# A change to a kernel

A Trainium2 kernel in raw Bass. Each change is traced through the code before it is run; then its result is given, and at the end why.

## The inputs

The reference program's inputs, by name, type and shape:

~~~text
x: float32 [4, 512, 256]
itok_B_34_63: int32 [4]
fside_Bx16xSxS_0: float32 [4, 16, 512, 512]
condB_gatescore: float32 [4]
mask_Bx1xSxS_bk0: bool [4, 1, 512, 512]
L0_cond_W_ada: float32 [256, 512]
L0_cond_b_ada: float32 [512]
L0_cond_Wq: float32 [256, 256]
L0_cond_bq: float32 [256]
L0_cond_Wk: float32 [256, 256]
L0_cond_bk: float32 [256]
L0_cond_Wv: float32 [256, 256]
L0_cond_bv: float32 [256]
L0_cond_Wo: float32 [256, 256]
L0_cond_bo: float32 [256]
L0_cond_W1: float32 [256, 1024]
L0_cond_b1: float32 [1024]
L0_cond_W2: float32 [1024, 256]
L0_cond_b2: float32 [256]
L0_cond_g2: float32 [256]
L0_cond_beta2: float32 [256]
L1_cond_Wq: float32 [256, 256]
L1_cond_bq: float32 [256]
L1_cond_Wk: float32 [256, 256]
L1_cond_bk: float32 [256]
L1_cond_Wv: float32 [256, 256]
L1_cond_bv: float32 [256]
L1_cond_Wo: float32 [256, 256]
L1_cond_bo: float32 [256]
L1_cond_W1: float32 [256, 1024]
L1_cond_b1: float32 [1024]
L1_cond_W2: float32 [1024, 256]
L1_cond_b2: float32 [256]
L1_cond_gamma1: float32 [256]
L1_cond_beta1: float32 [256]
L1_cond_gamma2: float32 [256]
L1_cond_beta2: float32 [256]
~~~

## The kernel

This version passes the check below. Parts that the changes do not touch are left out, as marked.

~~~python
import math
from collections import namedtuple
from contextlib import ExitStack
import numpy as np
import concourse.bass as bass
from concourse import mybir
F32 = mybir.dt.float32
BF16 = mybir.dt.bfloat16
U8 = mybir.dt.uint8
I32 = mybir.dt.int32
ALU = mybir.AluOpType
ACT = mybir.ActivationFunctionType
AX_X = mybir.AxisListType.X
P = 128
B, S, D = 4, 512, 256
H, DH, F = 16, 16, 1024
T = S // P
C = D // P
FC = F // P
G = 4
NG = H // G
QW = 32
PARTS = 3
VW = DH + 1
Q_ROLE = [0, 0, 1, 0, 2, 1]
K_ROLE = [0, 1, 0, 2, 0, 1]
ROLES = len(Q_ROLE)
ROWS = DH * ROLES
SHIFT = ROWS + PARTS
QSCALE = DH ** -0.5
EPS = 1e-5
BIG = 1e37
GELU_K = 1.702
NUM_STEPS, RESCALE = 100.0, 4000.0
ROUND = 12582912.0
TWO_PI_HI, TWO_PI_MID = 6.28125, 0.0019350051879882812
TWO_PI_LO = float(2 * np.pi - TWO_PI_HI - TWO_PI_MID)
PI_IN = 3.1415925
ATT = [(0, 0), (0, 1), (1, 0), (0, 2), (1, 1), (0, 3), (1, 2), (1, 3)]
STEPS = H * T
CHUNKS = 3
E_TILES = {0: STEPS, 1: H * CHUNKS}
PV_TILES = {0: 2 * H, 1: H}
RING = 12
AHEAD = 3
MASK_AHEAD = 6
LAG = 8
Y_SLOTS = 4 * (H + LAG)
KEEP = 6
P1_AT = {0: 0, 3: 512, 1: 640, 2: 1024}
P1 = 1280
CHUNK_TILES = [(0,), (3, 1), (2,)]
LAST = 10 ** 6
NORMS = [(0, 0, 0), (0, 1, 0), (0, 0, 1), (1, 0, 0), (0, 1, 1), (0, 2, 0), (1, 0, 1), (1, 1, 0), (0, 2, 1), (0, 3, 0),
         (1, 1, 1), (1, 2, 0), (0, 3, 1), (1, 3, 0), (1, 2, 1), (1, 3, 1)]
Plan = namedtuple("Plan", "tail turn out late ln2 t2 ffn f1 step f2 per early g1 g_step g2 g_per pre ln ada t1 qk qk_by v",
                  defaults=(None,) * 23)
PLANS = {
    ("start", 0): Plan(pre=(0, 0), ln=0, ada=0, t1=2, qk=4, qk_by=2, v=(12, 14)),
    ("X", -1): Plan(pre=(0, 1), ln=2, ada=6, t1=12, qk=14, qk_by=2),
    ("X", 0): Plan(tail=(0, 0), turn=5, out=(9, 10), late=(0, 1, (3, 4)), ln2=13, t2=19,
                   ffn=(0, 0), f1=(20, 21, 23, 24, 26, 27, 29, 30), step=0, f2=(33, 40), per=2.5,
                   pre=(1, 0), ln=48, t1=54, qk=56, qk_by=2, v=(64, 66)),
    ("Y", 0): Plan(tail=(0, 1), turn=5, out=(9, 10), ln2=13, t2=20,
                   pre=(0, 2), ln=22, ada=22, t1=30, qk=33, qk_by=3, v=(46, 48)),
    ("X", 1): Plan(tail=(1, 0), turn=4, out=(9, 12), ln2=15, t2=28,
                   ffn=(0, 1), f1=(1, 3, 5, 7, 10, 13, 15, 17), step=1, f2=(19, 29), per=2,
                   pre=(1, 1), ln=38, t1=44, qk=46, qk_by=2, v=(54, 56)),
    ("Y", 1): Plan(tail=(0, 2), turn=5, out=(9, 12), ln2=15, t2=32,
                   ffn=(1, 0), f1=(1, 3, 5, 7, 10, 13, 15, 17), step=1, f2=(20, 33), per=1.5,
                   pre=(0, 3), ln=22, ada=19, t1=45, qk=49, qk_by=4, v=(66, 70)),
    ("X", 2): Plan(tail=(1, 1), turn=4, out=(9, 12), ln2=15, t2=28,
                   ffn=(0, 2), f1=(1, 3, 5, 7, 10, 13, 15, 17), step=1, f2=(19, 29), per=2,
                   pre=(1, 2), ln=38, t1=44, qk=46, qk_by=2, v=(54, 56)),
    ("Y", 2): Plan(tail=(0, 3), turn=5, out=(9, 12), ln2=15, t2=28,
                   ffn=(1, 1), f1=(1, 3, 5, 7, 10, 13, 15, 17), step=1, f2=(19, 29), per=2,
                   early=(0, 3), g1=(38, 40, 41, 43, 44, 46, 47, 49), g_step=0, g2=(52, 59), g_per=2.5,
                   pre=(1, 3), ln=67, t1=73, qk=75, qk_by=2),
    ("Y", 3): Plan(tail=(1, 2), turn=5, out=(9, 10), late=(1, 3, (3, 4)), ln2=13, t2=19,
                   ffn=(1, 2), f1=(20, 21, 23, 24, 26, 27, 29, 30), step=0, f2=(33, 48), per=1.2),
    ("end", 3): Plan(tail=(1, 3), turn=1, out=(5, 6), ln2=9, t2=15,
                     ffn=(1, 3), f1=(17, 18, 19, 20, 21, 22, 23, 24), step=0, f2=(30, 40), per=2),
}
def bank_starts():
    for at in PLANS.values():
        starts = []
        if at.late:
            starts += [(at.late[2][i], 0, (*at.late[:2], "V", i, "v")) for i in range(2)]
        if at.tail:
            starts += [(at.out[i], 0, (*at.tail, "O", i, "v")) for i in range(2)]
        if at.t2 is not None:
            starts += [(at.t2, 1, (*at.tail, "T2", c, "a")) for c in range(C)]
        if at.ffn:
            starts += [(at.f1[f], 2, (*at.ffn, "F1", f, "va"[at.ffn[0]])) for f in range(FC)]
            starts += [(at.f2[i], 2, (*at.ffn, "F2", i, "v")) for i in range(2)]
        if at.early:
            starts += [(at.g1[f], 3, (*at.early, "F1", f, "va"[at.early[0]])) for f in range(FC)]
            starts += [(at.g2[i], 3, (*at.early, "F2", i, "v")) for i in range(2)]
        if at.pre:
            if at.ada is not None:
                starts += [(at.ada, 4, (*at.pre, "ada", 0, "a"))]
            starts += [(at.t1, 4, (*at.pre, "T1", c, "a")) for c in range(C)]
            starts += [(at.qk + i * at.qk_by, 4, (*at.pre, "QK", i, "v")) for i in range(2 * C)]
            if at.v:
                starts += [(at.v[i], 4, (*at.pre, "V", i, "v")) for i in range(2)]
        starts.sort(key=lambda start: (math.ceil(start[0]), start[1]))
        yield from (key for _, _, key in starts)
PHASES = [key for key in PLANS if key[0] in "XY"]
BANKS = list(bank_starts())
BANK_NO = {key[:4]: n for n, key in enumerate(BANKS)}
def place(l, b):
    return ATT.index((l, b))
def s_no(l, b, i):
    return STEPS * place(l, b) + i
def e_no(l, b, i):
    return sum(E_TILES[k] for k, _ in ATT[:place(l, b)]) + i
def pv_no(l, b, i):
    return sum(PV_TILES[k] for k, _ in ATT[:place(l, b)]) + i
def group_no(l, b, g):
    return NG * place(l, b) + g
def emptied(n):
    return sum(key[4] == BANKS[n][4] for key in BANKS[:n + 1])
def tile_of(s):
    part, j = s // (2 * G), s % (2 * G) // 2
    return part // 2 * G + j, part % 2 * 2 + s % 2
def masked_by_vector(b, s):
    return b == 0 and s % 4 == 1
def masks(b, s, vector):
    return sum(masked_by_vector(c, i) == vector for c in range(b + 1) for i in range(s + 1 if c == b else STEPS))
def shifted_by_vector(s):
    return s % 8 == 3
def shifts(b, s):
    same = [shifted_by_vector(i) == shifted_by_vector(s) for i in range(STEPS)]
    return b * sum(same) + sum(same[:s + 1])
def projected_before(ffn):
    n = 0
    for at in PLANS.values():
        if ffn in (at.ffn, at.early):
            return n
        n += at.pre is not None
def w_loads(n):
    return sum(i == 0 or ATT[i][0] != ATT[i - 1][0] for i in range(n + 1))
class Stream:
    def __init__(self, work):
        self.work = work
        self.due = next(work, None)
    def upto(self, slot):
        while self.due is not None and self.due <= slot:
            self.due = next(self.work, None)
def all_upto(streams, slot):
    for stream in streams:
        stream.upto(slot)
def the_rest(streams, slot):
    for s in range(slot, slot + 40):
        all_upto(streams, s)
    all_upto(streams, LAST)
def two_layers(nc, a, out):
    freqs = np.exp(np.arange(P, dtype=np.float32) * np.float32(-np.log(10000.0) / (P - 1)))
    freq_table = nc.inline_tensor(freqs.astype(np.float32).reshape(P, 1))
    freq_dram = freq_table.ap()
    bias_dram = a["fside_Bx16xSxS_0"].rearrange("b h (t p) k -> (b h) t p k", p=P)
    x_dram = a["x"].rearrange("b (t p) d -> b p t d", p=P)
    out_dram = out.rearrange("b (t p) d -> b p t d", p=P)
    mask_dram = a["mask_Bx1xSxS_bk0"].rearrange("b o (t p) k -> (b o) p t k", p=P)
    par = [{k.removeprefix(f"L{l}_cond_"): v for k, v in a.items() if k.startswith(f"L{l}_")} for l in range(2)]
    VECTORS = [(0, "bq", C), (0, "bk", C), (1, "bq", C), (1, "bk", C), (0, "b1", FC), (0, "g2", C), (0, "beta2", C),
               (1, "b1", FC), (1, "gamma2", C), (1, "beta2", C), (1, "gamma1", C), (1, "beta1", C)]
    N_COLS = sum(n for _, _, n in VECTORS)
    ROW_AT = {v[:2]: sum(n for _, _, n in VECTORS[:i]) for i, v in enumerate(VECTORS)}
    N_SWAPPED = 4 * C
    COL_AT = {v: at + (N_COLS if v[1] in ("bq", "bk") else 0) for v, at in ROW_AT.items()}
    GAMMA2 = ["g2", "gamma2"]
    with ExitStack() as ctx:
        def sb(name, shape, dt=F32):
            return ctx.enter_context(nc.sbuf_tensor(name, shape, dt))
        def ps(name, shape, dt=F32):
            return ctx.enter_context(nc.psum_tensor(name, shape, dt))
        def sem(name):
            return ctx.enter_context(nc.semaphore(name))
        wq, wk, wv, wo = ([sb(f"{n}{l}", [P, C, D]) for l in range(2)] for n in ("wq", "wk", "wv", "wo"))
        w1 = sb("w1", [P, C, F])
        w2 = sb("w2", [P, FC, D])
        cols = sb("cols", [P, N_COLS + N_SWAPPED])
        b1k = sb("b1k", [P, FC])
        bv_all, bo_all, b2_all = ([sb(f"{n}{l}", [P, D]) for l in range(2)] for n in ("bv_all", "bo_all", "b2_all"))
        gate = sb("gate", [P, B])
        ada4 = sb("ada4", [B, 2 * D])
        ada = sb("ada", [P, 2 * D])
        ident = sb("ident", [P, P])
        ident_b = sb("ident_b", [P, P], BF16)
        later = sb("later", [P, S], BF16)
        freq = sb("freq", [P, 1])
        step_i = sb("step_i", [P, B], I32)
        mask_neg = sb("mask_neg", [P, T, S], BF16)
        mask_row = sb("mask_row", [P, 3, T])
        res = [sb(f"res{b}", [P, T, D]) for b in range(B)]
        x1 = sb("x1", [P, T, D])
        xh = sb("xh", [P, T, D])
        hT, hT2 = (sb(n, [P, C, S]) for n in ("hT", "hT2"))
        stats = sb("stats", [P, T, 6])
        mv = sb("mv", [P, T, 2])
        var_eps, rstd, neg_half = (sb(n, [P, T]) for n in ("var_eps", "rstd", "neg_half"))
        craw = sb("craw", [P, S])
        ctxn = sb("ctxn", [P, T, P])
        ctxd = sb("ctxd", [P, C, S])
        inv_sum = sb("inv_sum", [P, T, G])
        q6 = sb("q6", [P, H, S], BF16)
        k6 = sb("k6", [P, H, S], BF16)
        vx = [sb(f"vx{l}", [P, T, VW * H + QW - VW]) for l in range(2)]
        tiles = sb("tiles", [P, RING, S])
        rmax = [sb(f"rmax{l}", [P, STEPS]) for l in range(2)]
        rneg = sb("rneg", [P, 2, G * T])
        mparts = sb("mparts", [P, 2, PARTS, G * T], BF16)
        mT = sb("mT", [PARTS * G * T, 2, P], BF16)
        prob = sb("prob", [P, G * T * S + 256])
        work = sb("work", [P, 4096])
        mask_u8 = sb("mask_u8", [P, T, S], U8)
        junk = sb("junk", [P, 2, S], BF16)
        prob0 = prob[:, 0:G * T * S].rearrange("p (x g k q) -> p x g k q", x=2, g=G, k=T)
        prob1 = prob[:, 0:KEEP * P1].rearrange("p (s n) -> p s n", n=P1)
        gT = work[:, :].rearrange("p (f n) -> p f n", f=FC)
        rem = work[:, 0:1024].rearrange("p (x n) -> p x n", x=2)
        part = work[:, 1024:4096].bitcast(BF16).rearrange("p (c x w n) -> p c x w n", c=C, x=2, w=PARTS)
        raw = [res[B - 1 - l][:, :, :].rearrange("p (x c) d -> p x c d", x=2) for l in range(2)]
        wada = prob[:, 0:1024].rearrange("p (c n) -> p c n", c=C)
        bada = prob[0:B, 1024:1536]
        emb = prob[:, 1536:1600].rearrange("p (i x b) -> p i x b", i=8, x=2)
        vec = prob[0:N_COLS, 1664:1792]
        swapped = prob[0:N_SWAPPED, 1792:1920]
        psS = ps("psS", [P, 2, S])
        psE = ps("psE", [P, 2, S])
        psC = ps("psC", [P, S])
        psM = ps("psM", [P, S])
        psD = ps("psD", [P, 2, S])
        def col(l, name, i):
            at = COL_AT[l, name] + i
            return cols[:, at:at + 1]
        def tile(b, s):
            return tiles[:, (b * STEPS + s) % RING, :]
        ada_in, vec_in, rows_in, made, embed, embed_act = (sem(n) for n in (
            "ada_in", "vec_in", "rows_in", "made", "embed", "embed_act"))
        step_in, ones_set, turned_vec = sem("step_in"), sem("ones_set"), sem("turned_vec")
        ada_filled, ada_ready, ada4_ready, cols_filled, cols_ready, small_ready = (sem(n) for n in (
            "ada_filled", "ada_ready", "ada4_ready", "cols_filled", "cols_ready", "small_ready"))
        qk_in, w_in, wo_in = ([sem(f"{n}{l}") for l in range(2)] for n in ("qk_in", "w_in", "wo_in"))
        w1_in, w2_in, wq_scaled = sem("w1_in"), sem("w2_in"), sem("wq_scaled")
        x_in, mask_in, mask_ready = [sem(f"x_in{b}") for b in range(B)], sem("mask_in"), sem("mask_ready")
# ... lines 248 to 260 left out
        N_ADA, N_VEC, N_ROWS = 16 * 2, 16 * len(VECTORS), 16 * 7
        N_MADE, N_EMBED, N_SMALL = 7, 15, 3
        N_ROLES = 16 * 2 * ROLES
        def wait_bank(eng, l, b, kind, i):
            eng.wait_ge(d_filled, BANK_NO[l, b, kind, i] + 1)
        def wait_emptied(eng, l, b, kind, i):
            n = BANK_NO[l, b, kind, i]
            eng.wait_ge(drained_a if BANKS[n][4] == "a" else drained_v, emptied(n))
        def wait_shifted(eng, b, s):
            eng.wait_ge(shifted_v if shifted_by_vector(s) else shifted_a, shifts(b, s))
# ... lines 271 to 273 left out
            def load_tile(n):
                if n >= RING:
                    sp.wait_ge(e_filled, e_no(0, (n - RING) // STEPS, (n - RING) % STEPS) + 1)
                h, t = tile_of(n % STEPS)
                sp.dma_start(tiles[:, n % RING, :], bias_dram[n // STEPS * H + h, t]).then_inc(tile_in[n % RING], 16)
            def load_x(b):
                sp.dma_start(res[b][:, :, :], x_dram[b]).then_inc(x_in[b], 16)
            def load_mask(b):
                if b:
                    sp.wait_ge(mask_ready, b)
                sp.dma_start(mask_u8[:, :, :], mask_dram[b]).then_inc(mask_in, 16)
            def load_w1(n):
                if n >= len(ATT) or (n and ATT[n][0] == ATT[n - 1][0]):
                    return
                if n:
                    wait_bank(sp, *ATT[n - 1], "F1", FC - 1)
                sp.dma_start(w1[:, :, :], par[ATT[n][0]]["W1"].rearrange("(c p) n -> p c n", p=P)).then_inc(w1_in, 16)
            def load_w2(n):
                if n >= len(ATT) or (n and ATT[n][0] == ATT[n - 1][0]):
                    return
                if n:
                    wait_bank(sp, *ATT[n - 1], "F2", 1)
                sp.dma_start(w2[:, :, :], par[ATT[n][0]]["W2"].rearrange("(c p) n -> p c n", p=P)).then_inc(w2_in, 16)
            def to_roles(l, b, c):
                sp.wait_ge(parts_ready, 4 * place(l, b) + 2 * c + 2)
                if place(l, b):
                    pl, pb = ATT[place(l, b) - 1]
                    if pl:
                        sp.wait_ge(e_filled, e_no(1, pb, CHUNKS * H // C * (c + 1)))
                    else:
                        sp.wait_ge(s_filled, s_no(0, pb, STEPS // C * (c + 1)))
                for x, (dst, roles) in enumerate(((q6, Q_ROLE), (k6, K_ROLE))):
                    for r, w in enumerate(roles):
                        sp.dma_start(dst[r * DH:(r + 1) * DH, c * H // C:(c + 1) * H // C, :], part[:, c, x, w, :]).then_inc(roles_in[c], 16)
            def max_rows(b, g):
                sp.wait_ge(m_drained, b * NG + g + 1)
                for w in range(PARTS):
                    sp.dma_start(q6[ROWS + w:ROWS + w + 1, g * G:(g + 1) * G, :], mT[w * G * T:(w + 1) * G * T, g % 2, :]).then_inc(m_rows, 16)
            def store(b):
                sp.wait_ge(y_ready, 2 * (b + 1))
                sp.dma_start(out_dram[b], x1[:, :, :]).then_inc(y_out, 16)
            def row_all(v, n):
                return v.rearrange("(a n) -> a n", a=1).to_broadcast([P, n])
            def load_w(l, dst, name, landed):
                sp.dma_start(dst[:, :, :], par[l][name].rearrange("(c p) n -> p c n", p=P)).then_inc(landed, 16)
            def load_raw(l):
                for x, name in enumerate(("Wq", "Wk")):
                    sp.dma_start(raw[l][:, x, :, :], par[l][name].rearrange("(c p) n -> p c n", p=P)).then_inc(qk_in[l], 16)
# ... lines 322 to 365 left out
            def in_x(b):
                at = PLANS["X", b]
                yield at.f1[-1] + 3
                load_w1(place(*at.ffn) + 1)
                yield at.f2[1] + 2 * FC / at.per + 2
                load_w2(place(*at.ffn) + 1)
                yield at.qk + at.qk_by + 4
                to_roles(*at.pre, 0)
                yield STEPS
                to_roles(*at.pre, 1)
# ... lines 376 to 412 left out
        def _(pool):
# ... lines 414 to 423 left out
            def swap_columns(l):
                pool.wait_ge(qk_in[l], 16 * 2)
                for x, (w, scale) in enumerate(((wq, QSCALE), (wk, 1.0))):
                    pool.tensor_scalar(w[l][:, :, :].rearrange("p c (n d h) -> p (c n) d h", n=C, d=DH),
                                       raw[l][:, x, :, :].rearrange("p c (n h d) -> p (c n) d h", n=C, d=DH),
                                       scale, None, ALU.mult).then_inc(wq_scaled, 1)
            def add_mask(b, s):
                if masked_by_vector(b, s):
                    return
                n = b * STEPS + s
                if s == 0:
                    pool.wait_ge(mask_ready, b + 1)
                pool.wait_ge(tile_in[n % RING], 16 * (n // RING + 1))
                pool.tensor_tensor(tile(b, s), tile(b, s), mask_neg[:, tile_of(s)[1], :], ALU.add).then_inc(masked_p, 1)
            def inv_std(l, b, which):
                n = NORMS.index((l, b, which))
                pool.wait_ge(stats_ready, n + 1)
                pool.tensor_tensor(rstd[:, :], var_eps[:, :], neg_half[:, :], ALU.pow).then_inc(rstd_ready, 1)
            def add_row(dst, src, row, done):
                pool.tensor_tensor(dst[:, :, :], src[:, :, :], row[:, :].unsqueeze(1).to_broadcast([P, T, D]), ALU.add).then_inc(done, 1)
            def add_bo(b):
                pool.wait_ge(rows_in, N_ROWS)
                wait_bank(pool, 0, b, "T1", C - 1)
                add_row(res[b], res[b], bo_all[0], bo_added)
            def add_b2(b):
                pool.wait_ge(norm_ready, T * (NORMS.index((0, b, 1)) + 1))
                add_row(res[b], res[b], b2_all[0], b2_added)
            def set_x1(b):
                wait_emptied(pool, 0, b, "F2", 1)
                if b:
                    pool.wait_ge(y_out, 16 * b)
                add_row(x1, res[b], bo_all[1], x1_set)
            def change_x1(b):
                pool.wait_ge(norm_ready, T * (NORMS.index((1, b, 1)) + 1))
                pool.tensor_tensor(x1[:, :, :], x1[:, :, :], res[b][:, :, :], ALU.subtract).then_inc(x1_sub, 1)
                pool.wait_ge(x1_sub, b + 1)
                add_row(x1, x1, b2_all[1], x1_b2)
            def diagonal(b, h):
                pool.wait_ge(e_done, e_no(1, b, CHUNKS * (h + 1)))
                at = h % KEEP * P1
                for blocks in (prob[:, at:at + 2048].rearrange("p (i n) -> p i n", i=2)[:, :, 0:P],
                               prob[:, at + 512:at + 768].rearrange("p (i n) -> p i n", i=2)):
                    pool.affine_select(out=blocks, in_=blocks, compare_op=ALU.is_ge, fill=0.0, base=0,
                                       pattern=[[0, 2], [1, P]], channel_multiplier=-1).then_inc(diagonal_done, 1)
            def second_norm(at):
                if not at.tail:
                    return
                l, b = at.tail
                yield at.ln2 + 2
                inv_std(l, b, 1)
                yield at.ln2 + 6
                if l:
                    change_x1(b)
                else:
                    add_b2(b)
            def projections(at):
                if not at.pre:
                    return
                l, b = at.pre
                yield at.ln + 2
                inv_std(l, b, 0)
                if not l:
                    yield at.t1 + 2
                    add_bo(b)
            def streams(at):
                return [Stream(second_norm(at)), Stream(projections(at))]
            pool.wait_ge(made, N_MADE)
            swap_columns(0)
            for t in (vx[0], vx[1]):
                pool.memset(t[:, :, :], 1.0).then_inc(ones_set, 1)
            inv_std(0, 0, 0)
            for s in range(MASK_AHEAD):
                add_mask(0, s)
            add_bo(0)
            pool.wait_ge(bo_added, 1)
            pool.memset(k6[ROWS:SHIFT, :, :], 1.0).then_inc(ones_set, 1)
            pool.wait_ge(ones_set, 3)
            swap_columns(1)
            for kind, b in PHASES:
                dense = streams(PLANS[kind, b])
                if kind == "X":
                    for s in range(STEPS):
                        if s + MASK_AHEAD < STEPS:
                            add_mask(b + 1, s + MASK_AHEAD)
                        all_upto(dense, s)
                    the_rest(dense, STEPS)
                    if b < 0:
                        for s in range(MASK_AHEAD):
                            add_mask(1, s)
                else:
                    for slot in range(Y_SLOTS):
                        u, i = divmod(slot, 4)
                        if u >= LAG and i == 3:
                            diagonal(b, u - LAG)
                        all_upto(dense, slot)
                    the_rest(dense, Y_SLOTS)
                    set_x1(b)
                    if b + 2 < B:
                        for s in range(MASK_AHEAD):
                            add_mask(b + 2, s)
            dense = streams(PLANS["end", B - 1])
            the_rest(dense, 0)
        @block.scalar
        def _(act):
            act.wait_ge(embed, N_EMBED)
            act.activation(emb[:, 4, :, :], emb[:, 3, :, :], ACT.Sin).then_inc(embed_act, 1)
            act.wait_ge(embed_act, 1)
            act.activation(emb[:, 5, :, :], emb[:, 4, :, :], ACT.Exp, scale=-1.0).then_inc(embed_act, 1)
            def from_max(b, s):
                if shifted_by_vector(s):
                    return
                act.wait_ge(s_drained, s_no(0, b, s) + 1)
                act.activation(tile(b, s), tile(b, s), ACT.Identity, scale=-1.0, bias=rmax[0][:, s:s + 1]).then_inc(shifted_a, 1)
            def exp0(b, s):
                part_no, j = s // (2 * G), s % (2 * G) // 2
                if s % (2 * G) == 0:
                    same = part_no >= 2 or b == 1
                    act.wait_ge(pv_done, pv_no(0, b, T * (part_no - 1)) if same else pv_no(0, b, 0))
                act.wait_ge(e_filled, e_no(0, b, s) + 1)
                act.activation(prob0[:, part_no % 2, j, :, s % 2 * P:(s % 2 + 1) * P],
                               psE[:, e_no(0, b, s) % 2, :].rearrange("p (k q) -> p k q", k=T), ACT.Exp, scale=-1.0).then_inc(e_done, 1)
            def exp1(b, h, p):
                if h < KEEP:
                    act.wait_ge(pv_done, pv_no(1, b, 0))
                else:
                    act.wait_ge(pv_done, pv_no(1, b, T * ((h - KEEP) // G + 1)))
                n = e_no(1, b, CHUNKS * h + p)
                act.wait_ge(e_filled, n + 1)
                lo = P1_AT[CHUNK_TILES[p][0]]
                hi = P1_AT[CHUNK_TILES[p][-1]] + S - CHUNK_TILES[p][-1] * P
                act.activation(prob1[:, h % KEEP, lo:hi], psE[:, n % 2, 0:hi - lo], ACT.Exp).then_inc(e_done, 1)
            def keep_context(l, b, g):
                act.wait_ge(pv_done, pv_no(l, b, PV_TILES[l] // NG * (g + 1)))
                if group_no(l, b, g):
                    act.wait_ge(raw_turned, group_no(l, b, g))
                act.activation(craw[:, :], psC[:, :], ACT.Copy).then_inc(raw_ready, 1)
            def keep_channels(l, b, c):
                act.wait_ge(ctx_turned, C * place(l, b) + c + 1)
                if place(l, b):
                    wait_bank(act, *ATT[place(l, b) - 1], "O", 1)
                act.activation(ctxd[:, c, :], psM[:, :], ACT.Copy).then_inc(ctx_ready, 1)
            def max_out(b, g):
                act.wait_ge(m_filled, b * NG + g + 1)
                if b * NG + g >= 2:
                    act.wait_ge(m_rows, 16 * PARTS * (b * NG + g - 1))
                act.activation(mT[:, g % 2, :], psM[:, :].bitcast(BF16)[0:PARTS * G * T, 0:P], ACT.Copy).then_inc(m_drained, 1)
            def keep_turned(l, b, kind):
                for c in range(C):
                    n = BANK_NO[l, b, kind, c]
                    wait_bank(act, l, b, kind, c)
                    if kind == "T2":
                        scale, shift = col(l, GAMMA2[l], c), col(l, "beta2", c)
                    elif l:
                        scale, shift = col(l, "gamma1", c), col(l, "beta1", c)
                    else:
                        scale, shift = 1.0, 0.0
                    dst = hT2 if kind == "T2" else hT
                    act.activation(dst[:, c, :], psD[:, n % 2, :], ACT.Identity, scale=scale, bias=shift).then_inc(drained_a, 1)
            def keep_ada(b):
                n = BANK_NO[0, b, "ada", 0]
                wait_bank(act, 0, b, "ada", 0)
                if b:
                    act.wait_ge(norm_ready, T * (NORMS.index((0, b - 1, 0)) + 1))
                act.activation(ada[:, :], psD[:, n % 2, :], ACT.Copy).then_inc(drained_a, 1)
            def keep_high(l, b, i):
                c, x = divmod(i, 2)
                n = BANK_NO[l, b, "QK", i]
                act.wait_ge(roles_in[c], N_ROLES * place(l, b))
                wait_bank(act, l, b, "QK", i)
                act.activation(part[:, c, x, 0, :], psD[:, n % 2, :], ACT.Identity, bias=col(l, "bk" if x else "bq", c)).then_inc(high_ready, 1)
            def gate0(b, f):
                n = BANK_NO[0, b, "F1", f]
                if f in (2, 5):
                    act.wait_ge(roles_in[f // 5], N_ROLES * projected_before((0, b)))
                wait_bank(act, 0, b, "F1", f)
                act.activation(gT[:, f, :], psD[:, n % 2, :], ACT.Tanh, scale=GELU_K / 2, bias=b1k[:, f:f + 1]).then_inc(sig_ready, 1)
            def gelu1(b, f):
                n = BANK_NO[1, b, "F1", f]
                if f in (2, 5):
                    act.wait_ge(roles_in[f // 5], N_ROLES * projected_before((1, b)))
                wait_bank(act, 1, b, "F1", f)
                act.activation(gT[:, f, :], psD[:, n % 2, :], ACT.Gelu, bias=col(1, "b1", f)).then_inc(drained_a, 1)
            def tail(at):
                if not at.tail:
                    return
                l, b = at.tail
                yield at.turn - 1
                keep_context(l, b, NG - 1)
                yield at.turn + 3
                keep_channels(l, b, 1)
            def second_norm(at):
                if not at.tail:
                    return
                yield at.t2 + 1
                keep_turned(*at.tail, "T2")
            def feed_forward(which, f1, step):
                for f in range(FC if which else 0):
                    l, b = which
                    yield f1[f] + step + 1
                    if l:
                        gelu1(b, f)
                    else:
                        gate0(b, f)
            def projections(at):
                if not at.pre:
                    return
                l, b = at.pre
                if not l:
                    yield at.ada + 1
                    keep_ada(b)
                yield at.t1 + 1
                keep_turned(l, b, "T1")
                for i in range(2 * C):
                    yield at.qk + i * at.qk_by + 1
                    keep_high(l, b, i)
            def streams(at):
                return [Stream(tail(at)), Stream(second_norm(at)), Stream(feed_forward(at.ffn, at.f1, at.step)),
                        Stream(feed_forward(at.early, at.g1, at.g_step)), Stream(projections(at))]
            def phase_x(b, dense):
                for s in range(AHEAD - 1):
                    from_max(b + 1, s)
                for s in range(STEPS):
                    if s + AHEAD - 1 < STEPS:
                        from_max(b + 1, s + AHEAD - 1)
                    exp0(b + 1, s)
                    g = s // (4 * G) - 1
                    if g >= 0 and s % (4 * G) == 5:
                        keep_context(0, b + 1, g)
                    if s == 2 * 4 * G + 11:
                        keep_channels(0, b + 1, 0)
                    all_upto(dense, s)
                the_rest(dense, STEPS)
            def phase_y(b, dense):
                for slot in range(Y_SLOTS):
                    u, i = divmod(slot, 4)
                    if u >= LAG and i < CHUNKS:
                        exp1(b, u - LAG, i)
                    if i == 0 and u % G == 1 and G < u <= H + 1:
                        max_out(b, u // G - 1)
                    if i == 0 and u >= LAG + G and (u - LAG) % G == 1 and (u - LAG) // G - 1 < NG - 1:
                        keep_context(1, b, (u - LAG) // G - 1)
                    if slot == 4 * (LAG + 2 * G + 3):
                        keep_channels(1, b, 0)
                    all_upto(dense, slot)
                the_rest(dense, Y_SLOTS)
            act.wait_ge(small_ready, N_SMALL)
            keep_ada(0)
            keep_turned(0, 0, "T1")
            for i in range(2 * C):
                keep_high(0, 0, i)
            for kind, b in PHASES:
                dense = streams(PLANS[kind, b])
                if kind == "X":
                    phase_x(b, dense)
                else:
                    phase_y(b, dense)
            the_rest(streams(PLANS["end", B - 1]), 0)
        @block.tensor
        def _(pe):
            m_last = []
            n_begun = 0
            def bank(l, b, kind, i):
                nonlocal n_begun
                n = BANK_NO[l, b, kind, i]
                assert n == n_begun, (BANKS[n], BANKS[n_begun])
                n_begun += 1
                if n >= 2:
                    wait_emptied(pe, *BANKS[n - 2][:4])
                return psD[:, n % 2, :]
            def m_bank(freed, value):
                if m_last:
                    pe.wait_ge(*m_last.pop())
                m_last.append((freed, value))
                return psM[:, :]
            def transposed(l, b, kind):
                src = res[b] if (l, kind) == (0, "T1") else xh
                which = kind == "T2"
                dst = [bank(l, b, kind, c) for c in range(C)]
                for t in range(T):
                    pe.wait_ge(norm_ready, T * NORMS.index((l, b, int(which))) + t + 1)
                    for c in range(C):
                        mm = pe.transpose(dst[c][:, t * P:(t + 1) * P], src[:, t, c * P:(c + 1) * P], ident[:, :])
                        if t == T - 1:
                            mm.then_inc(d_filled, 1)
            def ada_rows(b):
                dst = bank(0, b, "ada", 0)
                pe.matmul(dst, ident[0:B, b:b + 1].to_broadcast([B, P]), ada4[:, :], start=True, stop=True).then_inc(d_filled, 1)
            def project_qk(l, b, i):
                n, x = divmod(i, 2)
                dst = bank(l, b, "QK", i)
                for c in range(C):
                    if i == 0:
                        wait_emptied(pe, l, b, "T1", c)
                    mm = pe.matmul(dst, (wk if x else wq)[l][:, c, n * P:(n + 1) * P], hT[:, c, :], start=c == 0, stop=c == C - 1)
                mm.then_inc(d_filled, 1)
            def project_v(l, b, i):
                dst = bank(l, b, "V", i)
                for t in (2 * i, 2 * i + 1):
                    for c in range(C):
                        mm = pe.matmul(dst[:, t % 2 * D:(t % 2 + 1) * D], hT[:, c, t * P:(t + 1) * P], wv[l][:, c, :],
                                       start=c == 0, stop=c == C - 1)
                mm.then_inc(d_filled, 1)
            def output(l, b, i):
                dst = bank(l, b, "O", i)
                pe.wait_ge(ctx_ready, C * place(l, b) + C)
                for t in (2 * i, 2 * i + 1):
                    for c in range(C):
                        mm = pe.matmul(dst[:, t % 2 * D:(t % 2 + 1) * D], ctxd[:, c, t * P:(t + 1) * P], wo[l][:, c, :],
                                       start=c == 0, stop=c == C - 1)
                mm.then_inc(d_filled, 1)
            def inner(l, b, f, c):
                if f == 0 and c == 0:
                    pe.wait_ge(w1_in, 16 * w_loads(place(l, b)))
                if c == 0:
                    bank(l, b, "F1", f)
                if f == 0:
                    wait_emptied(pe, l, b, "T2", c)
                n = BANK_NO[l, b, "F1", f]
                mm = pe.matmul(psD[:, n % 2, :], w1[:, c, f * P:(f + 1) * P], hT2[:, c, :], start=c == 0, stop=c == C - 1)
                if c == C - 1:
                    mm.then_inc(d_filled, 1)
            def outer(l, b, t, f):
                n = BANK_NO[l, b, "F2", t // 2]
                if t == 0 and f == 0:
                    pe.wait_ge(w2_in, 16 * w_loads(place(l, b)))
                if t % 2 == 0 and f == 0:
                    bank(l, b, "F2", t // 2)
                if t == 0:
                    wait_emptied(pe, l, b, "F1", f)
                mm = pe.matmul(psD[:, n % 2, t % 2 * D:(t % 2 + 1) * D], gT[:, f, t * P:(t + 1) * P], w2[:, f, :],
                               start=f == 0, stop=f == FC - 1)
                if t % 2 and f == FC - 1:
                    mm.then_inc(d_filled, 1)
            def scores0(b, s):
                h, t = tile_of(s)
                n = s_no(0, b, s)
                if s % (STEPS // C) == 0:
                    pe.wait_ge(roles_in[s * C // STEPS], N_ROLES * (place(0, b) + 1))
                if n >= 2:
                    pe.wait_ge(s_drained, n - 1)
                pe.matmul(psS[:, n % 2, :], q6[0:ROWS, h, t * P:(t + 1) * P], k6[0:ROWS, h, :], start=True, stop=True).then_inc(s_filled, 1)
            def turn(b, s):
                n = e_no(0, b, s)
                if n >= 2:
                    pe.wait_ge(e_done, n - 1)
                wait_shifted(pe, b, s)
                for kt in range(T):
                    mm = pe.transpose(psE[:, n % 2, kt * P:(kt + 1) * P], tile(b, s)[:, kt * P:(kt + 1) * P], ident[:, :])
                mm.then_inc(e_filled, 1)
            def values0(b, part_no, kt):
                g, half = divmod(part_no, 2)
                if kt == 0:
                    pe.wait_ge(e_done, e_no(0, b, 2 * G * (part_no + 1)))
                    if part_no == 0:
                        wait_emptied(pe, 0, b, "V", 1)
                    if half == 0:
                        pe.wait_ge(raw_ready, group_no(0, b, g))
                for j in range(G):
                    at = VW * (g * G + j)
                    mm = pe.matmul(psC[j * QW:(j + 1) * QW, half * S // 2:(half + 1) * S // 2], vx[0][:, kt, at:at + QW],
                                   prob0[:, part_no % 2, j, kt, :], start=kt == 0, stop=kt == T - 1)
                mm.then_inc(pv_done, 1)
            def scores1(b, h, t):
                n = s_no(1, b, h * T + t)
                if t == 0 and h % (H // C) == 0:
                    pe.wait_ge(roles_in[h * C // H], N_ROLES * (place(1, b) + 1))
                pe.wait_ge(s_drained, n - 1)
                pe.matmul(psS[:, n % 2, 0:(t + 1) * P], q6[0:ROWS, h, t * P:(t + 1) * P], k6[0:ROWS, h, 0:(t + 1) * P],
                          start=True, stop=True).then_inc(s_filled, 1)
            def turned_scores(b, h, p):
                n = e_no(1, b, CHUNKS * h + p)
                if h % G == 0 and p == 0:
                    pe.wait_ge(m_rows, 16 * PARTS * (b * NG + h // G + 1))
                pe.wait_ge(e_done, n - 1)
                for kt in CHUNK_TILES[p]:
                    lo, w = P1_AT[kt] - P1_AT[CHUNK_TILES[p][0]], S - kt * P
                    mm = pe.matmul(psE[:, n % 2, lo:lo + w], k6[0:SHIFT, h, kt * P:(kt + 1) * P], q6[0:SHIFT, h, kt * P:S],
                                   start=True, stop=True)
                mm.then_inc(e_filled, 1)
            def values1(b, g):
                pe.wait_ge(diagonal_done, 2 * (H * b + G * (g + 1)))
                if g == 0:
                    wait_emptied(pe, 1, b, "V", 1)
                pe.wait_ge(raw_ready, group_no(1, b, g))
                for kt in range(T):
                    for j in range(G):
                        h = g * G + j
                        mm = pe.matmul(psC[j * QW:(j + 1) * QW, kt * P:S], vx[1][:, kt, VW * h:VW * h + QW],
                                       prob1[:, h % KEEP, P1_AT[kt]:P1_AT[kt] + S - kt * P], start=kt == 0, stop=kt == T - 1)
                    mm.then_inc(pv_done, 1)
            def turn_context(l, b, g):
                n = group_no(l, b, g)
                dst = m_bank(ctx_normed, n + 1)
                pe.wait_ge(raw_ready, n + 1)
                for t in range(T):
                    mm = pe.transpose(dst[:, t * P:(t + 1) * P], craw[:, t * P:(t + 1) * P], ident[:, :])
                mm.then_inc(raw_turned, 1)
            def turn_channels(l, b, c):
                n = C * place(l, b) + c
                dst = m_bank(ctx_ready, n + 1)
                pe.wait_ge(ctx_normed, group_no(l, b, 2 * c + 1) + 1)
                for t in range(T):
                    mm = pe.transpose(dst[:, t * P:(t + 1) * P], ctxn[:, t, :], ident[:, :])
                mm.then_inc(ctx_turned, 1)
            def turn_max(b, g):
                dst = m_bank(m_drained, b * NG + g + 1)
                pe.wait_ge(mparts_ready, b * NG + g + 1)
                pe.transpose(dst.bitcast(BF16)[0:PARTS * G * T, 0:P], mparts[:, g % 2, :, :].rearrange("p w r -> p (w r)"), ident_b[:, :])\
                    .then_inc(m_filled, 1)
            def tail(at):
                if not at.tail:
                    return
                l, b = at.tail
                if l:
                    yield 0
                    values1(b, NG - 1)
                else:
                    for kt in range(T):
                        yield kt
                        values0(b, 2 * NG - 1, kt)
                if at.late:
                    for i in range(2):
                        yield at.late[2][i]
                        project_v(*at.late[:2], i)
                yield at.turn
                turn_context(l, b, NG - 1)
                yield at.turn + 2
                turn_channels(l, b, 1)
                for i in range(2):
                    yield at.out[i]
                    output(l, b, i)
            def second_norm(at):
                if not at.tail:
                    return
                yield at.t2
                transposed(*at.tail, "T2")
            def feed_forward(which, f1, step, f2, per):
                if not which:
                    return
                l, b = which
                for f in range(FC):
                    for c in range(C):
# ... lines 866 to 886 left out
            def streams(at):
                return [Stream(tail(at)), Stream(second_norm(at)), Stream(feed_forward(at.ffn, at.f1, at.step, at.f2, at.per)),
                        Stream(feed_forward(at.early, at.g1, at.g_step, at.g2, at.g_per)), Stream(projections(at))]
# ... lines 890 to 905 left out
            def phase_y(b, dense):
                for slot in range(Y_SLOTS):
                    u, i = divmod(slot, 4)
                    if u < H:
                        scores1(b, u, i)
                    if u >= LAG and i < CHUNKS:
                        turned_scores(b, u - LAG, i)
                    if i == 0 and u % G == 1 and G < u <= H + 1:
                        turn_max(b, u // G - 1)
                    if i == 3 and u >= LAG + G and (u - LAG) % G == 0:
                        values1(b, (u - LAG) // G - 1)
                    if i == 1 and u >= LAG + G and (u - LAG) % G == 2 and (u - LAG) // G - 1 < NG - 1:
                        turn_context(1, b, (u - LAG) // G - 1)
                    if slot == 4 * (LAG + 2 * G + 3) - 1:
                        turn_channels(1, b, 0)
                    all_upto(dense, slot)
                the_rest(dense, Y_SLOTS)
            pe.wait_ge(ada_ready, 1)
# ... lines 924 to 957 left out
        def _(dve):
# ... lines 959 to 961 left out
            def link(ins):
                nonlocal n_embed
                n_embed += 1
                ins.then_inc(embed, 1)
                dve.wait_ge(embed, n_embed)
            steps = 0
            def mark(ins):
                nonlocal steps
                steps += 1
                ins.then_inc(v_step, 1)
                return steps
            def measure(src, half, landed=None, count=0):
                if landed is not None:
                    dve.wait_ge(landed, count)
                for t in (2 * half, 2 * half + 1):
                    last = mark(dve.bn_stats(stats[:, t, :], src[:, t, :]))
                return last
            def gather(last):
                dve.wait_ge(v_step, last)
                for t in range(T):
                    last = mark(dve.bn_aggr(mv[:, t, :], stats[:, t, :]))
                return last
            def spread(last):
                dve.wait_ge(v_step, last)
                dve.tensor_scalar(var_eps[:, :], mv[:, :, 1], EPS, None, ALU.add).then_inc(stats_ready, 1)
# ... lines 987 to 1025 left out
            def own_emptied(l, b, kind, i):
                wait_emptied(dve, l, b, kind, i)
            def normalise(l, b, which, src, half):
                n = NORMS.index((l, b, which))
                dve.wait_ge(rstd_ready, n + 1)
                for t in (2 * half, 2 * half + 1):
                    dve.tensor_scalar(xh[:, t, :], src[:, t, :], mv[:, t, 0:1], rstd[:, t:t + 1], ALU.subtract, ALU.mult)\
                        .then_inc(norm_ready, 1)
            def modulate(b, half):
                wait_emptied(dve, 0, b, "ada", 0)
                dve.wait_ge(rstd_ready, NORMS.index((0, b, 0)) + 1)
                for t in (2 * half, 2 * half + 1):
                    last = mark(dve.scalar_tensor_tensor(out=res[b][:, t, :], in0=res[b][:, t, :], scalar=mv[:, t, 0:1],
                                                         in1=ada[:, 0:D], op0=ALU.subtract, op1=ALU.mult))
                dve.wait_ge(v_step, last)
                for t in (2 * half, 2 * half + 1):
                    dve.scalar_tensor_tensor(out=res[b][:, t, :], in0=res[b][:, t, :], scalar=rstd[:, t:t + 1],
                                             in1=ada[:, D:2 * D], op0=ALU.mult, op1=ALU.add).then_inc(norm_ready, 1)
            def norm(l, b, which, src, at):
                yield at
                measure(src, 0)
                yield at + 1
                spread(gather(measure(src, 1)))
                for half in range(2):
                    yield at + 4 + half
                    normalise(l, b, which, src, half)
            def add_residual(l, b, kind, i, dst, src):
                n = BANK_NO[l, b, kind, i]
                wait_bank(dve, l, b, kind, i)
                dve.tensor_tensor(dst[:, 2 * i:2 * i + 2, :], psD[:, n % 2, :].rearrange("p (t d) -> p t d", t=2),
                                  src[:, 2 * i:2 * i + 2, :], ALU.add).then_inc(drained_v, 1)
            def add_attention(l, b, i):
                if l:
                    dve.wait_ge(x1_set, b + 1)
                    add_residual(1, b, "O", i, x1, x1)
                else:
                    dve.wait_ge(bo_added, b + 1)
                    add_residual(0, b, "O", i, res[b], res[b])
            def add_feed_forward(b, i):
                dve.wait_ge(b2_added, b + 1)
                add_residual(0, b, "F2", i, res[b], res[b])
            def finish(b, i):
                dve.wait_ge(x1_b2, b + 1)
                add_residual(1, b, "F2", i, x1, x1)
                own_emptied(1, b, "F2", i)
                dve.scalar_tensor_tensor(out=x1[:, 2 * i:2 * i + 2, :], in0=x1[:, 2 * i:2 * i + 2, :], scalar=gate[:, b:b + 1],
                                         in1=res[b][:, 2 * i:2 * i + 2, :], op0=ALU.mult, op1=ALU.add).then_inc(y_ready, 1)
            def gated(b, f):
                n = BANK_NO[0, b, "F1", f]
                dve.wait_ge(sig_ready, FC * b + f + 1)
                last = mark(dve.tensor_scalar(gT[:, f, :], gT[:, f, :], 1.0, 0.5, ALU.add, ALU.mult))
                dve.wait_ge(v_step, last)
                dve.scalar_tensor_tensor(out=gT[:, f, :], in0=psD[:, n % 2, :], scalar=col(0, "b1", f), in1=gT[:, f, :],
                                         op0=ALU.add, op1=ALU.mult).then_inc(drained_v, 1)
            def split(l, b, i):
                c, x = divmod(i, 2)
                n = BANK_NO[l, b, "QK", i]
                high, middle, low = (part[:, c, x, w, :] for w in range(PARTS))
                dve.wait_ge(high_ready, 2 * C * place(l, b) + i + 1)
                dve.scalar_tensor_tensor(out=rem[:, x, :], in0=psD[:, n % 2, :], scalar=col(l, "bk" if x else "bq", c), in1=high,
                                         op0=ALU.add, op1=ALU.subtract).then_inc(drained_v, 1)
                own_emptied(l, b, "QK", i)
                last = mark(dve.tensor_copy(middle, rem[:, x, :]))
                dve.wait_ge(v_step, last)
                dve.tensor_tensor(low, rem[:, x, :], middle, ALU.subtract).then_inc(parts_ready, 1)
            def keep_values(l, b, i):
                n = BANK_NO[l, b, "V", i]
                wait_bank(dve, l, b, "V", i)
                dve.wait_ge(rows_in, N_ROWS)
                if b:
                    dve.wait_ge(pv_done, pv_no(l, b - 1, PV_TILES[l]))
                dst = vx[l][:, 2 * i:2 * i + 2, 0:VW * H].rearrange("p t (h e) -> p t h e", e=VW)[:, :, :, 0:DH]
                dve.tensor_tensor(dst, psD[:, n % 2, :].rearrange("p (t h d) -> p t h d", t=2, h=H),
                                  bv_all[l][:, :].rearrange("p (h d) -> p h d", d=DH).unsqueeze(1).to_broadcast([P, 2, H, DH]),
                                  ALU.add).then_inc(drained_v, 1)
            def measure_mask(b):
                low, inf, nan = (mask_row[:, i, :] for i in range(3))
                dve.wait_ge(mask_in, 16 * (b + 1))
                last = mark(dve.tensor_reduce(low, mask_u8[:, :, :], AX_X, ALU.min))
                dve.wait_ge(v_step, last)
                last = mark(dve.tensor_scalar(inf, low, 3e38, 1e3, ALU.mult, ALU.mult))
                dve.wait_ge(v_step, last)
                return mark(dve.tensor_tensor(nan, inf, inf, ALU.subtract))
            def turn_mask(b, last):
                if b:
                    dve.wait_ge(masked_p, masks(b - 1, STEPS - 1, False))
                    dve.wait_ge(masked_v, masks(b - 1, STEPS - 1, True))
                dve.wait_ge(v_step, last)
                for t in range(T):
                    ins = dve.tensor_scalar(mask_neg[:, t, :], mask_u8[:, t, :], -BIG, mask_row[:, 2, t:t + 1], ALU.mult, ALU.add)
                ins.then_inc(mask_ready, 1)
            def add_mask(b, s):
                n = b * STEPS + s
                dve.wait_ge(mask_ready, b + 1)
                dve.wait_ge(tile_in[n % RING], 16 * (n // RING + 1))
                dve.tensor_tensor(tile(b, s), tile(b, s), mask_neg[:, tile_of(s)[1], :], ALU.add).then_inc(masked_v, 1)
            def add_bias(b, s):
                n = s_no(0, b, s)
                if masked_by_vector(b, s):
                    dve.wait_ge(masked_v, masks(b, s, True))
                else:
                    dve.wait_ge(masked_p, masks(b, s, False))
                dve.wait_ge(s_filled, n + 1)
                dve.tensor_tensor_reduce(tile(b, s), psS[:, n % 2, :], tile(b, s), 1.0, -3e38, ALU.add, ALU.max,
                                         rmax[0][:, s:s + 1]).then_inc(s_drained, 1)
            def from_max(b, s):
                if not shifted_by_vector(s):
                    return
                dve.wait_ge(s_drained, s_no(0, b, s) + 1)
                dve.tensor_scalar(tile(b, s), tile(b, s), rmax[0][:, s:s + 1], -1.0, ALU.subtract, ALU.mult).then_inc(shifted_v, 1)
            def find_max(b, h, t):
                n = s_no(1, b, h * T + t)
                w = (t + 1) * P
                dve.wait_ge(s_filled, n + 1)
                if h or t >= 2:
                    dve.wait_ge(s_drained, n - 1)
                dve.tensor_tensor_reduce(junk[:, n % 2, 0:w], psS[:, n % 2, 0:w], later[:, S - w:S], 1.0, -3e38, ALU.add, ALU.max,
                                         rmax[1][:, h * T + t:h * T + t + 1]).then_inc(s_drained, 1)
# ... lines 1144 to 1157 left out
            def divide_by_sums(l, b, g):
                rows = psM[:, :].rearrange("p (t j e) -> p t j e", t=T, e=QW)
                dve.wait_ge(raw_turned, group_no(l, b, g) + 1)
                if g % 2 == 0 and group_no(l, b, g):
                    dve.wait_ge(ctx_turned, group_no(l, b, g) // 2)
                last = mark(dve.reciprocal(inv_sum[:, :, :], rows[:, :, :, DH]))
                dve.wait_ge(v_step, last)
                dst = ctxn[:, :, g % 2 * G * DH:(g % 2 + 1) * G * DH].rearrange("p t (j d) -> p t j d", d=DH)
                dve.tensor_tensor(dst, rows[:, :, :, 0:DH], inv_sum[:, :, :].unsqueeze(3).to_broadcast([P, T, G, DH]), ALU.mult)\
                    .then_inc(ctx_normed, 1)
# ... lines 1168 to 1179 left out
            def second_norm(at):
                if not at.tail:
                    return
                l, b = at.tail
                yield at.ln2
                own_emptied(l, b, "O", 1)
                yield from norm(l, b, 1, x1 if l else res[b], at.ln2)
# ... lines 1187 to 1222 left out
            def mask_rows(b, at):
                if b >= B:
                    return
                yield at[0]
                last = measure_mask(b)
                yield at[1]
                turn_mask(b, last)
            def streams(at):
                return [Stream(tail(at)), Stream(second_norm(at)), Stream(feed_forward(at.ffn, at.f1, at.step, at.f2, at.per)),
                        Stream(feed_forward(at.early, at.g1, at.g_step, at.g2, at.g_per)), Stream(projections(at))]
# ... lines 1233 to 1247 left out
            def phase_y(b, dense):
                for slot in range(Y_SLOTS):
                    u, i = divmod(slot, 4)
                    if u < H:
                        find_max(b, u, i)
                    if i == 0 and u % G == 0 and G <= u <= H:
                        split_max(b, u // G - 1)
                    if i == 2 and u >= LAG + G and (u - LAG) % G == 2 and (u - LAG) // G - 1 < NG - 1:
                        divide_by_sums(1, b, (u - LAG) // G - 1)
                    all_upto(dense, slot)
                the_rest(dense, Y_SLOTS)
            dve.wait_ge(made, N_MADE)
# ... lines 1260 to 1277 left out
_NAMES = ("x itok_B_34_63 fside_Bx16xSxS_0 condB_gatescore mask_Bx1xSxS_bk0 "
# ... lines 1279 to 1282 left out
def kernel(**inputs):
# ... lines 1284 to 1289 left out
    for name in _NAMES:
        v = _np.ascontiguousarray(inputs[name])
        arrays[f"in_{name}"] = v
        args[name] = nc.dram_tensor(f"in_{name}", v.shape, _mybir.dt.from_np(v.dtype), kind="ExternalInput").ap()
    out = nc.dram_tensor("out", (B, S, D), F32, kind="ExternalOutput").ap()
# ... lines 1295 to 1298 left out
~~~

## The check

Each version is built for the chip and then run in the instruction-level simulator with its race detector on. The run must end, and the outputs must be finite and agree with the reference within bounds. A version can fail by a data race, a semaphore race, a deadlock, NaN or inf, wrong values, a read of memory that it has not written, or a refusal by the build. The simulator fills memory that was never written with NaN and refuses most reads of bytes that still belong to an earlier tile. The race detector takes semaphore waits and drains, with what follows from them, as order. Queue order serves between TensorE's matmuls and transposes, except in the row-tile case below; on another engine it does not order a compute instruction's write after an earlier compute instruction's read, whatever the distance. It also counts as data races, when nothing orders them, two engines on one PSUM bank and 32-partition quadrant, reads included; two matmuls from different row tiles of one tiling mode into one bank and quadrant; and two Pool instructions in which different Q7 cores both read or both write the same 16 partitions, the cores being counted from each operand's start partition. A wait on an engine's compute instruction covers its earlier compute instructions. Most reads of SBUF or PSUM bytes last written under another tensor's name are refused, padding included.

## Change 1, to the kernel above

~~~diff
--- before.py
+++ after.py
@@ -44,7 +44,7 @@
 RING = 12
 AHEAD = 3
 MASK_AHEAD = 6
-LAG = 8
+LAG = 6
 Y_SLOTS = 4 * (H + LAG)
 KEEP = 6
 P1_AT = {0: 0, 3: 512, 1: 640, 2: 1024}
@@ -662,7 +662,7 @@
                         max_out(b, u // G - 1)
                     if i == 0 and u >= LAG + G and (u - LAG) % G == 1 and (u - LAG) // G - 1 < NG - 1:
                         keep_context(1, b, (u - LAG) // G - 1)
-                    if slot == 4 * (LAG + 2 * G + 3):
+                    if slot == 4 * (LAG + 2 * G + 3) - 1:
                         keep_channels(1, b, 0)
                     all_upto(dense, slot)
                 the_rest(dense, Y_SLOTS)
~~~

### Trace

1. Hunk 1 sets LAG = 6 and so Y_SLOTS = 4*(16+6) = 88 instead of 96. It moves turned_scores, exp1, diagonal, values1, keep_context, turn_context, divide_by_sums and turn_channels inside phase Y (psE, psC, psM, prob, craw, ctxn, ctxd). Hunk 2 puts ScalarE's keep_channels(1,b,0) at slot 4*(6+8+3)-1 = 67. No shape or buffer grows.

2. Maximum rows against their consumer. turn_max and max_out run at u = 5, 9, 13, 17. turned_scores for h = 0, 4, 8, 12 runs at u = 6, 10, 14, 18 and waits `m_rows, 16 * PARTS * (b * NG + h // G + 1)`. Each turn_max stands four slots ahead of its consumer. VectorE's split_max calls are at u = 4, 8, 12, 16, earlier still. Its body is left out, but its calls do not move.

3. Diagonals and values. TensorE's values1 is at i = 3 of u = 10, 14, 18 for g = 0, 1, 2; g = 3 stays in the next tail. Pool's diagonal for heads 3, 7, 11 is at slots 39, 55, 71, ahead of slots 43, 59, 75. ScalarE's exp1 for h = 6 is at u = 12 and needs pv_done of group 0 (slot 43); h = 10 at u = 16 needs group 1 (slot 59); h = 14 at u = 20 needs group 2 (slot 75). The ring of six heads in prob is guarded by those counts rather than by LAG. Head 15 ends at slot 87, the last trip.

4. psM has a new order. Formerly it was max2 (u=13), ctx0 (14), max3 (17), ctx1 and channels0 (18). Now TensorE takes max1 at slot 36, ctx0 at 49, max2 at 52, ctx1 at 65, channels0 at 67, max3 at 68, ctx2 at 81. `m_bank` waits for the previous user each time, whatever that user is, so overwriting is ordered. Can the waits form a cycle?

5. ctx0 at 49 needs m_drained of max1 (ScalarE 36) and raw_ready (keep_context, ScalarE 44, after values1 at 43). divide_by_sums(0) is at VectorE slot 50; max2 at 52 needs it. VectorE before that needs scores1 only up to slot 50. No cycle. ScalarE's max_out(2) at 52 needs m_filled from the same slot, and everything before it is supplied.

6. ctx1 at 65 needs max_out(2) and keep_context(1), ScalarE slot 60, after values1(1) at 59. VectorE divides at 66. turn_channels at 67 waits that ctx_normed. max3 at 68 then waits `ctx_ready`, which keep_channels raises.

7. At the old position keep_channels would be slot 68, and in phase_y `max_out` precedes it there: max_out(3) would wait for m_filled while TensorE waited for ctx_ready. Hunk 2 puts keep_channels at 67, ahead of max_out(3), so that loop is open. Its own wait, ctx_turned, comes from TensorE's slot 67, which needs nothing from ScalarE slot 68.

8. ctx2 at 81 waits m_drained of max3 and raw_ready from ScalarE slot 76. divide_by_sums(2) at 82 waits `ctx_turned, group_no // 2`, met by slot 67, so ctxn is not overwritten early. ctxd is guarded by `wait_bank(act, ..., "O", 1)`, an output issued at slots 10 to 12.

9. Do dense streams fall past slot 88? The latest printed Y entries are Y2: t1=73, qk=75 to 81. `the_rest(dense, Y_SLOTS)` runs what remains slot by slot on every engine. BANKS is built from PLANS without LAG, so the assert in `bank` still holds. Y1's V banks at 66 and 70 touch psD only.

10. q6 and k6 reuse: to_roles waits e_filled for 24*(c+1) chunks, now met at slot 54 for c = 0. The wait is a count, so the DMA follows the reads. In Y0, if the sync queue blocks there from about slot 40, TensorE reaches 54 with groups 0 and 1 only; group 2 is first needed at 56. No cycle. in_y is left out, so where max_rows and to_roles stand in it cannot be confirmed; a blocking entry ahead of max_rows would have less slack than before.

11. Start of phase Y: exp1 for h < 6 waits pv_no(1,b,0), all earlier values, so prob0 is free although the phase reaches it eight slots sooner. psE uses `e_done, n - 1`. vx[1] is guarded by the V emptied wait, even for Y3's late projection at slots 3 and 4.

12. Nothing printed fails. The riskiest spot is psM around slots 65 to 68, closed by `if slot == 4 * (LAG + 2 * G + 3) - 1:` on ScalarE together with m_bank's wait. The residual doubt is the unseen sync stream. The forecast is a pass.

Verdict before the run: it passes the check (chance of passing: 87 in 100).

### Result

The version passed the check. It also gave the right result on a Trainium2 chip.

## Why change 1 passed

A near version deadlocked:

~~~text
DeadlockException: Deadlock detected!
simulate(): machine quiescent with 16 timeline(s) still parked — deadlock:
  Core 0: PE waits for ACT, ACT waits for PE.
  Core 0: PE is stuck at I-5723 (EventSemaphore, just before kernel.py:831): ctx_ready (Sem155)
~~~

From that version to this one:

~~~diff
--- before.py
+++ after.py
@@ -663,5 +663,5 @@
                     if i == 0 and u >= LAG + G and (u - LAG) % G == 1 and (u - LAG) // G - 1 < NG - 1:
                         keep_context(1, b, (u - LAG) // G - 1)
-                    if slot == 4 * (LAG + 2 * G + 3):
+                    if slot == 4 * (LAG + 2 * G + 3) - 1:
                         keep_channels(1, b, 0)
                     all_upto(dense, slot)
~~~

The likeliest break is the shared bank psM in phase Y near slot 67. With `LAG = 6`, TensorE issues `turn_channels(1, b, 0)` at slot 67 and `turn_max` for group 3 at slot 68. The latter's `m_bank` first waits on `ctx_ready`, which ScalarE's `keep_channels` raises. `max_out(b, 3)` also falls at slot 68 (u = 17), and phase_y issues it before a `keep_channels` placed in that slot.

In the near version `keep_channels` stood at `4 * (LAG + 2 * G + 3)` = 68. ScalarE therefore waited in `max_out` on `m_filled`, while TensorE waited for `ctx_ready` before the transpose that raises `m_filled`. The message names that cycle, "PE waits for ACT, ACT waits for PE", with PE stuck on `ctx_ready`. It does not name ScalarE's semaphore; `m_filled` is the likely one from the code.

The `- 1` puts `keep_channels` at slot 67, ahead of `max_out(b, 3)`, so its increment can happen. At `LAG = 8` the same expression gave slot 76, u = 19, where no `max_out` runs; group 3's had already run at slot 68.

The rule comes from the code and the message: each queue issues in order, so an increment must not stand behind a wait that depends on it.

The trace in hindsight. Step 7 decided it: it found the `max_out` / `ctx_ready` loop and the slot that opens it, which the near run confirms. The psM order of steps 4 to 6 (36, 49, 52, 65, 67, 68, 81) recounts correctly, as do the values at 43, 59, 75 and the diagonals at 39, 55, 71, 87.

Step 10 rested on the left-out `in_y` with a guessed "about slot 40", and step 2 on the left-out split_max body. Step 9's "on every engine" is printed for four engines, not for the sync queue. The pass settles in the simulator that the unseen sync order does not block this schedule; the correct chip result is a separate observation.

To carry over. When a lag constant shifts some streams of a software pipeline but not others, list the users of each shared PSUM bank in the new slot order. Where two fall in one slot, check on every engine that the increment freeing the bank is issued before the wait of the next user.
